# A change to a kernel

A Trainium2 kernel in raw Bass. Each change is traced through the code before it is run; then its result is given, and at the end why.

## The inputs

From the reference program:

~~~python
kernel_name = 'mk_seq_preln_d1_jaxref_r8_0cb931'
~~~

The reference program's inputs, by name, type and shape:

~~~text
L0_attn_x: float32 [4, 512, 128]
L0_attn_W_B: float32 [128, 128]
L0_attn_b_B: float32 [128]
L0_attn_W_C: float32 [128, 128]
L0_attn_b_C: float32 [128]
L0_attn_W_dt1: float32 [128, 32]
L0_attn_b_dt1: float32 [32]
L0_attn_W_dt2: float32 [32, 128]
L0_attn_b_dt2: float32 [128]
L0_attn_omega_base: float32 [128]
L0_attn_D: float32 [128]
L0_attn_W_out: float32 [128, 128]
L0_attn_b_out: float32 [128]
L0_ffn_Wr: float32 [8, 128]
L0_ffn_W1: float32 [8, 512, 128]
L0_ffn_W2: float32 [8, 128, 512]
L0_ffn_W3: float32 [8, 512, 128]
~~~

## The kernel

This version passes the check below. Parts that the changes do not touch are left out, as marked.

~~~python
from contextlib import ExitStack
import math
import numpy as np
import concourse.bass as bass
from concourse import mybir
P = 128
F32 = mybir.dt.float32
F32R = mybir.dt.float32r
BF16 = mybir.dt.bfloat16
I32 = mybir.dt.int32
U32 = mybir.dt.uint32
ALU = mybir.AluOpType
ACT = mybir.ActivationFunctionType
AX = mybir.AxisListType
BATCH, SEQ, DIM = 4, 512, 128
TOKENS = BATCH * SEQ
NT = TOKENS // P
TB = SEQ // P
EXPERTS, FF = 8, 512
NE = EXPERTS - 1
KF = FF // P
TILES = (TOKENS + NE * (P - 1)) // P
REGION = NT
TAIL = TILES - TOKENS // P
SORTED = NE * REGION + TAIL
ROW = DIM + 2
TOKENS_OFF = 2 * TOKENS
EPS = 1e-5
SET_LN_EXP, SET_SILU_SIN = 6, 18
MAGIC = 1.5 * 2.0 ** 23
ZROWS = 2
TWO_PI = 6.283185
def build(nc, x, vecs, b_dt1, rows, w_b, w_c, w_dt1t, w_dt2, w_out, w_rt, w_ff, out, scratch):
    with ExitStack() as ctx:
        def sb(name, shape, dt=F32):
            return ctx.enter_context(nc.sbuf_tensor(name, shape, dt))
        def sem(name):
            return ctx.enter_context(nc.semaphore(name))
        bank = [ctx.enter_context(nc.psum_tensor(f"bank{i}", [P, 512], F32)) for i in range(8)]
        wB, wC, wO = sb("wB", [P, DIM]), sb("wC", [P, DIM]), sb("wO", [P, DIM])
        wd1t, wd2, bd1 = sb("wd1t", [32, DIM]), sb("wd2", [32, DIM]), sb("bd1", [32, 1])
        wdt, bdt = sb("wdt", [P, DIM]), sb("bdt", [P, 1])
        wR = sb("wR", [P, EXPERTS])
        w_e0 = sb("w_e0", [P, 3 * FF])
        stage = sb("stage", [P, 2, 3 * FF])
        vec = sb("vec", [P, 4])
        turn = sb("turn", [P, 1])
        RANKS_AT = TB * EXPERTS
        half_pi = sb("half_pi", [P, 1])
        row = sb("row", [P, 2, DIM])
        ident = sb("ident", [P, P])
# ... lines 52 to 57 left out
        mv = sb("mv", [P, NT, 2])
        rstd, vpe = sb("rstd", [P, NT]), sb("vpe", [P, NT])
# ... lines 60 to 62 left out
        xnT = sb("xnT", [P, TOKENS])
        one = sb("one", [P, SEQ])
# ... lines 65 to 67 left out
        xn2S = sb("xn2S", [P, SEQ])
        pay = sb("pay", [P, NT, ROW])
        sil = sb("sil", [P, 2, FF])
        hT0 = sb("hT0", [P, KF, SEQ])
        y0T = sb("y0T", [P, SEQ])
        y0 = xnT[:].rearrange("p (j d) -> p j d", d=DIM)
# ... lines 74 to 92 left out
        SPLIT = 2 * 3 * FF
        HELD = 5
        with ExitStack() as early:
            def eb(name, shape, dt=F32):
                return early.enter_context(nc.sbuf_tensor(name, shape, dt))
            eb("held", [P, HELD * SPLIT])
            r_pos = eb("r_pos", [P, TOKENS])
            r_log = eb("r_log", [P, TOKENS])
            r_abs, cum, kph, tph = (eb(n, [P, SEQ]) for n in ("r_abs", "cum", "kph", "tph"))
            names = ("nf", "naf", "sn", "cs", "cc", "csn", "mr", "mi", "ret")
            nf, naf, sn, cs, cc, csn, mr, mi, ret = (eb(n, [P, SEQ]) for n in names)
            cont = eb("cont", [P, TOKENS])
            CmT = eb("CmT", [P, TOKENS])
        wx = sb("wx", [P, NE, 2, 3 * FF], F32R)
        xs = sb("xs", [P, 2, ROW])
        xh, xl = sb("xh", [P, 2, P], F32R), sb("xl", [P, 2, P], F32R)
        hN = sb("hN", [P, 2, FF])
        hh, hl = sb("hh", [P, 2, FF], F32R), sb("hl", [P, 2, FF], F32R)
        ys = sb("ys", [P, TILES * DIM])
        s_xb = [sem(f"s_x{b}") for b in range(BATCH)]
        s_w, s_v, s_e0, s_zero, w_hi, w_lo = (sem(n) for n in ("s_w", "s_v", "s_e0", "s_zero", "w_hi", "w_lo"))
        s_st = [sem("s_st0"), sem("s_st1")]
        c_ones, c_id, c_pool, c_dve = sem("c_ones"), sem("c_id"), sem("c_pool"), sem("c_dve")
        zeros_set, seen_set, tok_set = sem("zeros_set"), sem("seen_set"), sem("tok_set")
        wdt_mm, wdt_sb, bdt_sb = sem("wdt_mm"), sem("wdt_sb"), sem("bdt_sb")
        ln1_var, ln1_rstd, dstep = sem("ln1_var"), sem("ln1_rstd"), sem("dstep")
        xn_ready, xn_T, xnT_ready = sem("xn_ready"), sem("xn_T"), sem("xnT_ready")
        dt_mm, b_mm, c_mm = sem("dt_mm"), sem("b_mm"), sem("c_mm")
        pos_done, abs_done, exp_done, log_done = sem("pos_done"), sem("abs_done"), sem("exp_done"), sem("log_done")
        cont_done, cm_done, pstep, base_done = sem("cont_done"), sem("cm_done"), sem("pstep"), sem("base_done")
        nf_done, naf_done, sin_done, cos_done = sem("nf_done"), sem("naf_done"), sem("sin_done"), sem("cos_done")
        ret_done, y_mm, x2_done = sem("ret_done"), sem("y_mm"), sem("x2_done")
        ln2_var, ln2_rstd, xn2_done = sem("ln2_var"), sem("ln2_rstd"), sem("xn2_done")
        xn2S_ready = sem("xn2S_ready")
        xn2_T, xn2T_ready, pay_done, lg_mm = sem("xn2_T"), sem("xn2T_ready"), sem("pay_done"), sem("lg_mm")
        h_mm, sil_done, h_done, down0_mm = sem("h_mm"), sem("sil_done"), sem("h_done"), sem("down0_mm")
        y0T_ready, y0_T = sem("y0T_ready"), sem("y0_T")
# ... lines 130 to 133 left out
        base_out, s_base = sem("base_out"), sem("s_base")
# ... lines 135 to 138 left out
        def batch(t, b):
            return t[:, bass.ds(b * SEQ, SEQ)]
        def tiles(t, b):
            return t[:, bass.ds(b * TB, TB), :]
        def hold(eng):
            eng.wait_ge(c_id, 1)
        scr_tiles = scratch.rearrange("(t p) c -> t p c", p=P)
        block = ctx.enter_context(nc.Block())
        @block.sync
        def _(sp):
            for b in range(BATCH):
                sp.dma_start(xt[:, b * TB:(b + 1) * TB, :],
                             x[b * SEQ:(b + 1) * SEQ, :].rearrange("(j p) d -> p j d", p=P)).then_inc(s_xb[b], 16)
            sp.dma_start(row[:], rows.partition_broadcast(P)).then_inc(s_v, 16)
            sp.wait_ge(s_w, 16 * 8)
            sp.dma_start(w_e0[:], w_ff[:, 0:3 * FF]).then_inc(s_e0, 16)
            def load_expert(e):
                sp.dma_start(stage[:, (e - 1) % 2, :], w_ff[:, e * 3 * FF:(e + 1) * 3 * FF]).then_inc(s_st[(e - 1) % 2], 16)
            load_expert(1)
            load_expert(2)
            sp.wait_ge(zeros_set, 1)
            sp.dma_start(scratch.rearrange("(p t c) d -> p t (c d)", p=P, c=ZROWS),
                         zrow[:].rearrange("p (o c) -> p o c", o=1).to_broadcast([P, SORTED // ZROWS, ZROWS * ROW])).then_inc(s_zero, 16)
            for e in range(3, EXPERTS):
                sp.wait_ge(w_lo, e - 2)
                load_expert(e)
            def load_tile(t, q):
                place = sp.value_load(place_of[0:1, bass.ds(t, 1)], min_val=0, max_val=SORTED - 1)
                sp.dma_start(xs[:, q, :], scr_tiles[bass.ds(place, 1)].rearrange("o p c -> (o p) c")).then_inc(s_xs[q], 16)
            sp.wait_ge(places_ready, 1)
            sp.wait_ge(s_sort, 16 * NT)
            for t in range(2):
                load_tile(t, t)
            sp.wait_ge(base_out, BATCH)
            sp.dma_start(out.rearrange("(j p) d -> p j d", p=P), y0).then_inc(s_base, 16)
            with sp.Fori(1, TILES // 2) as i:
                for q in range(2):
                    t = 2 * i + q
                    sp.wait_ge(xs_T, t - 1)
                    sp.wait_ge(dgate, t - 1)
                    sp.wait_ge(dtok, t - 1)
                    load_tile(t, q)
        @block.gpsimd
        def _(pool):
# ... lines 183 to 189 left out
            pool.affine_select(out=tri[:], in_=ones_bf[:], compare_op=ALU.is_ge, fill=0.0, base=-1,
                               pattern=[[1, P]], channel_multiplier=-1).then_inc(c_pool, 1)
            pool.memset(half_pi[:], math.pi / 2).then_inc(c_pool, 1)
            pool.memset(zrow[:], 0.0).then_inc(zeros_set, 1)
            pool.wait_ge(ln1_var, 1)
            for b in range(BATCH):
                of = slice(b * TB, (b + 1) * TB)
                pool.tensor_tensor(rstd[:, of], vpe[:, of], minus_half[:, of], ALU.pow).then_inc(ln1_rstd, 1)
            pool.iota(eidx[:], pattern=[[0, TB], [1, NE]], base=0, channel_multiplier=0,
                      allow_small_or_imprecise_dtypes=True).then_inc(c_pool, 1)
            pool.iota(starts[:], pattern=[[REGION, NE]], base=0, channel_multiplier=0,
# ... lines 201 to 219 left out
            def low_parts(e):
                pool.wait_ge(w_hi, e)
                pool.tensor_tensor(wx[:, e - 1, 1, :], stage[:, (e - 1) % 2, :],
                                   wx[:, e - 1, 0, :].bitcast(F32), ALU.subtract).then_inc(w_lo, 1)
            def sort_rows(b):
                pool.wait_ge(pay_gate, b + 1)
                pool.wait_ge(pay_done, b + 1)
                pool.wait_ge(pos_ready, b + 1)
                for j in range(b * TB, (b + 1) * TB):
                    pool.indirect_dma_start(scratch, bass.IndirectOffsetOnAxis(pos_i[:, j:j + 1], 0),
                                            pay[:, j, :], None).then_inc(s_sort, 16)
            low_parts(1)
            low_parts(2)
            for b, experts in enumerate(((3,), (4,), (5,), (6, 7))):
                pool.wait_ge(ln2_var, b + 1)
                pool.tensor_tensor(rstd[:, 0:TB], vpe[:, 0:TB], minus_half[:, 0:TB], ALU.pow).then_inc(ln2_rstd, 1)
                if b == 1:
                    pool.wait_ge(tok_set, 1)
                    pool.wait_ge(s_zero, 16)
                if b:
                    sort_rows(b - 1)
                for e in experts:
                    low_parts(e)
            sort_rows(BATCH - 1)
            pool.wait_ge(s_base, 16)
            for t in range(TILES):
                pool.wait_ge(dtok, t + 1)
                pool.wait_ge(dy, t + 1)
                pool.indirect_dma_start(out, bass.IndirectOffsetOnAxis(ytok[:, t:t + 1], 0),
                                        ys[:, t * DIM:(t + 1) * DIM], None, bounds_check=TOKENS - 1,
                                        oob_is_err=False, compute_op=ALU.add).then_inc(s_out, 16)
            pool.wait_ge(s_out, 16 * TILES)
        @block.scalar
        def _(act):
            for dst, src in ((wd1t, w_dt1t), (wd2, w_dt2), (bd1, b_dt1), (vec, vecs), (wB, w_b), (wC, w_c),
                             (wO, w_out), (wR, w_rt)):
                act.dma_start(dst[:], src).then_inc(s_w, 16)
            def load_table(which):
                act.add_instruction(mybir.InstLoadActFuncSet(
                    name=nc.get_next_instruction_name(), act_func_set_id=which, ins=[], outs=[]))
            load_table(SET_LN_EXP)
            act.wait_ge(wdt_mm, 1)
            act.activation(wdt[:], bank[1][:, 0:DIM], ACT.Copy).then_inc(wdt_sb, 1)
            def keep_turned(b, q):
                hold(act)
                act.wait_ge(xn_T, b + 1)
                act.activation(batch(xnT, b), bank[4 * q][:], ACT.Copy).then_inc(xnT_ready, 1)
            def softplus_and_c(b):
                act.wait_ge(dt_mm, b + 1)
                act.wait_ge(bdt_sb, 1)
                act.activation(r_abs[:], bank[1][:], ACT.Abs, bias=bdt[:, 0:1]).then_inc(abs_done, 1)
                hold(act)
                act.wait_ge(abs_done, b + 1)
                act.activation(batch(r_log, b), r_abs[:], ACT.Exp, scale=-1.0).then_inc(exp_done, 1)
                hold(act)
                act.wait_ge(exp_done, b + 1)
                act.activation(batch(r_log, b), batch(r_log, b), ACT.Ln, bias=1.0).then_inc(log_done, 1)
                hold(act)
                act.wait_ge(c_mm, b + 1)
                act.activation(batch(CmT, b), bank[3][:], ACT.Identity, bias=vec[:, 1:2]).then_inc(cm_done, 1)
            keep_turned(0, 0)
            keep_turned(1, 1)
            softplus_and_c(0)
            keep_turned(2, 0)
            softplus_and_c(1)
            keep_turned(3, 1)
            softplus_and_c(2)
            softplus_and_c(3)
            load_table(SET_SILU_SIN)
            def phase(b, first=False):
                act.wait_ge(nf_done, b + 1)
                if not first:
                    act.wait_ge(ret_done, b)
                act.activation(naf[:], nf[:], ACT.Abs).then_inc(naf_done, 1)
                act.activation(sn[:], nf[:], ACT.Sin, scale=-TWO_PI).then_inc(sin_done, 1)
                act.wait_ge(naf_done, b + 1)
                act.activation(cs[:], naf[:], ACT.Sin, scale=-TWO_PI, bias=half_pi[:, 0:1]).then_inc(cos_done, 1)
            def high_parts(e):
                q = (e - 1) % 2
                act.wait_ge(s_st[q], 16 * ((e + 1) // 2))
                act.activation(wx[:, e - 1, 0, :], stage[:, q, :], ACT.Copy).then_inc(w_hi, 1)
# ... lines 301 to 315 left out
            def keep_y0(b):
                act.wait_ge(down0_mm, KF * (b + 1))
                if b:
                    act.wait_ge(y0_T, b)
                act.activation(y0T[:], bank[7][:], ACT.Copy).then_inc(y0T_ready, 1)
            def exponentials(b):
                load_table(SET_LN_EXP)
                act.wait_ge(z_ready, b + 1)
                act.activation(tiles(ex, b), tiles(ex, b), ACT.Exp).then_inc(rt_exp, 1)
                load_table(SET_SILU_SIN)
# ... lines 326 to 397 left out
        @block.tensor
        def _(pe):
            mm = pe.matmul
            pe.wait_ge(s_w, 16 * 8)
            mm(bank[1][:, 0:DIM], wd1t[:], wd2[:], start=True, stop=True)
            mm(bank[1][:, DIM:DIM + 1], wd2[:], bd1[:], start=True, stop=True).then_inc(wdt_mm, 1)
            pe.wait_ge(c_id, 1)
            pe.wait_ge(wdt_sb, 1)
            pe.wait_ge(bdt_sb, 1)
            def turn(b, first=False):
                pe.wait_ge(xn_ready, b + 1)
                if not first:
                    pe.wait_ge(xnT_ready, b - 1)
                for j in range(TB):
                    last = pe.transpose(bank[4 * (b % 2)][:, j * P:(j + 1) * P], xn[:, b * TB + j, :], ident[:])
                last.then_inc(xn_T, 1)
            def project(b, first=False):
                pe.wait_ge(xnT_ready, b + 1)
                if not first:
                    pe.wait_ge(abs_done, b)
                    pe.wait_ge(pos_done, b)
                mm(bank[1][:], wdt[:], batch(xnT, b), start=True, stop=True).then_inc(dt_mm, 1)
                if not first:
                    pe.wait_ge(cont_done, b)
                mm(bank[2][:], wB[:], batch(xnT, b), start=True, stop=True).then_inc(b_mm, 1)
                if not first:
                    pe.wait_ge(cm_done, b)
                mm(bank[3][:], wC[:], batch(xnT, b), start=True, stop=True).then_inc(c_mm, 1)
            for b in range(BATCH):
                turn(b, b < 2)
                if b:
                    project(b - 1, b == 1)
            project(BATCH - 1)
            def out_proj(b, first=False):
                pe.wait_ge(ret_done, b + 1)
                if not first:
                    pe.wait_ge(x2_done, b)
                for j in range(TB):
                    last = mm(bank[4][:, j * DIM:(j + 1) * DIM], ret[:, j * P:(j + 1) * P], wO[:], start=True, stop=True)
                last.then_inc(y_mm, 1)
            def turn2(b, first=False):
                pe.wait_ge(xn2_done, b + 1)
                if not first:
                    pe.wait_ge(xn2S_ready, b)
                for j in range(TB):
                    last = pe.transpose(bank[5][:, j * P:(j + 1) * P], xn2[:, j, :], ident[:])
                last.then_inc(xn2_T, 1)
            def logits(b, first=False):
                pe.wait_ge(xn2S_ready, b + 1)
                if not first:
                    pe.wait_ge(z_ready, b)
                    pe.wait_ge(rank_read, b)
                for j in range(TB):
                    last = mm(bank[6][:, j * EXPERTS:(j + 1) * EXPERTS], xn2S[:, j * P:(j + 1) * P], wR[:], start=True, stop=True)
                last.then_inc(lg_mm, 1)
            def hidden0(b, k):
                if b or k >= 2:
                    pe.wait_ge(h_done, KF * b + k - 1)
                pair = 2 * (k % 2)
                mm(bank[pair][:], w_e0[:, k * P:(k + 1) * P], batch(xn2T, b), start=True, stop=True)
                mm(bank[pair + 1][:], w_e0[:, FF + k * P:FF + (k + 1) * P], batch(xn2T, b), start=True, stop=True).then_inc(h_mm, 1)
            def down0(b, k):
                pe.wait_ge(h_done, KF * b + k + 1)
                if b and k == 0:
                    pe.wait_ge(base_out, b)
                mm(bank[7][:], w_e0[:, 2 * FF + k * DIM:2 * FF + (k + 1) * DIM], hT0[:, k, :],
                   start=(k == 0), stop=(k == KF - 1)).then_inc(down0_mm, 1)
            def turn_y0(b):
                pe.wait_ge(y0T_ready, b + 1)
                for j in range(TB):
                    last = pe.transpose(bank[7][:, j * P:(j + 1) * P], y0T[:, j * P:(j + 1) * P], ident[:])
                last.then_inc(y0_T, 1)
            def ranks(b):
                pe.wait_ge(oh_done, b + 1)
                pe.wait_ge(z_ready, b + 1)
                if b:
                    pe.wait_ge(seen_done, b)
                else:
                    pe.wait_ge(seen_set, 1)
                at = RANKS_AT
                past = seen[:].rearrange("p (o e) -> p o e", o=1).to_broadcast([P, TB, NE])
                mm(bank[6][:, at:at + TB * NE], tri[:], tiles(oh, b), start=True, stop=False)
                mm(bank[6][:, at:at + TB * NE], ones_bf[:], past, start=False, stop=False)
                for j in range(TB - 1):
                    after = oh[:, b * TB + j:b * TB + j + 1, :].to_broadcast([P, TB - 1 - j, NE])
                    last = mm(bank[6][:, at + (j + 1) * NE:at + TB * NE], ones_bf[:], after, start=False, stop=(j == TB - 2))
                if b == BATCH - 1:
                    at += TB * NE
                    mm(bank[6][:, at:at + NE], ones_bf[:], seen[:], start=True, stop=False)
                    for j in range(TB):
                        last = mm(bank[6][:, at:at + NE], ones_bf[:], oh[:, b * TB + j, :], start=False, stop=(j == TB - 1))
                last.then_inc(rank_mm, 1)
            out_proj(0, True)
            turn2(0, True)
            logits(0, True)
            pe.wait_ge(s_e0, 16)
            pe.wait_ge(pos_done, BATCH)
            pe.wait_ge(cont_done, BATCH)
            pe.wait_ge(cm_done, BATCH)
            for b in range(1, BATCH):
                out_proj(b)
                if b >= 2:
# ... lines 500 to 504 left out
                down0(b - 1, 0)
                hidden0(b - 1, 2)
                logits(b)
                down0(b - 1, 1)
                hidden0(b - 1, 3)
                down0(b - 1, 2)
                down0(b - 1, 3)
# ... lines 512 to 525 left out
            PARTS = ((0, 0), (1, 0), (0, 1))
            def weights(e, part, at, n):
                return wx[:, bass.ds(e, 1), part, at:at + n].rearrange("p o n -> p (o n)")
            def up(bk, m, e, t, q):
                for n, (low, part) in enumerate(PARTS):
                    last = mm(bank[bk][:], (xh, xl)[low][:, q, :], weights(e, part, m * FF, FF), start=(n == 0), stop=(n == 2))
                return last
            def expert(t):
                return pe.value_load(expert_of[0:1, bass.ds(t, 1)], min_val=0, max_val=NE - 1)
# ... lines 535 to 586 left out
        def _(dve):
            count = [0]
            def link(ins):
                count[0] += 1
                ins.then_inc(dstep, 1)
                dve.wait_ge(dstep, count[0])
            def statistics(n):
                for j in range(n):
                    last = dve.bn_aggr(mv[:, j, :], st[:, j, :])
                link(last)
                return dve.tensor_scalar(vpe[:, 0:n], mv[:, 0:n, 1:2].rearrange("p n o -> p (n o)"), EPS, None, ALU.add)
            for b in range(BATCH):
                dve.wait_ge(s_xb[b], 16)
                for j in range(b * TB, (b + 1) * TB):
                    last = dve.bn_stats(st[:, j:j + 1, :], xt[:, j:j + 1, :])
            link(last)
            statistics(NT).then_inc(ln1_var, 1)
            dve.wait_ge(wdt_sb, 1)
            dve.tensor_tensor(bdt[:], bank[1][:, DIM:DIM + 1], vec[:, 2:3], ALU.add).then_inc(bdt_sb, 1)
            dve.tensor_scalar(turn[:], vec[:, 3:4], 1.0 / (2.0 * math.pi), None, ALU.mult).then_inc(c_dve, 1)
            def normalise(b):
                dve.wait_ge(ln1_rstd, b + 1)
                for j in range(b * TB, (b + 1) * TB):
                    last = dve.tensor_scalar(xn[:, j, :], xt[:, j, :], mv[:, j, 0:1], rstd[:, j:j + 1],
                                             ALU.subtract, ALU.mult)
                last.then_inc(xn_ready, 1)
            def contents(b):
                dve.wait_ge(abs_done, b + 1)
                dve.tensor_scalar(batch(r_pos, b), bank[1][:], bdt[:, 0:1], 0.0, ALU.add, ALU.max).then_inc(pos_done, 1)
                dve.wait_ge(b_mm, b + 1)
                dve.scalar_tensor_tensor(out=batch(cont, b), in0=bank[2][:], scalar=vec[:, 0:1], in1=batch(xnT, b),
                                         op0=ALU.add, op1=ALU.mult).then_inc(cont_done, 1)
            for b in range(BATCH):
                normalise(b)
            def phases(b):
                dve.wait_ge(log_done, b + 1)
                link(dve.tensor_tensor_scan(cum[:], batch(r_pos, b), batch(r_log, b), 0.0, ALU.add, ALU.add))
                dve.tensor_scalar(tph[:], cum[:], turn[:, 0:1], None, ALU.mult)
                link(dve.tensor_scalar(kph[:], cum[:], turn[:, 0:1], MAGIC, ALU.mult, ALU.add))
                if b:
                    dve.wait_ge(sin_done, b)
                    dve.wait_ge(naf_done, b)
                dve.scalar_tensor_tensor(out=nf[:], in0=kph[:], scalar=MAGIC, in1=tph[:],
                                         op0=ALU.subtract, op1=ALU.subtract).then_inc(nf_done, 1)
            def memory_sin(b):
                dve.wait_ge(sin_done, b + 1)
                link(dve.tensor_tensor(csn[:], batch(cont, b), sn[:], ALU.mult))
                link(dve.tensor_tensor_scan(mi[:], one[:], csn[:], 0.0, ALU.mult, ALU.add))
            def memory_cos(b):
                dve.wait_ge(cos_done, b + 1)
                link(dve.tensor_tensor(cc[:], batch(cont, b), cs[:], ALU.mult))
                link(dve.tensor_tensor_scan(mr[:], one[:], cc[:], 0.0, ALU.mult, ALU.add))
            def retrieve(b):
                link(dve.tensor_tensor(csn[:], mi[:], sn[:], ALU.mult))
                link(dve.tensor_tensor(cc[:], mr[:], cs[:], ALU.mult))
                link(dve.tensor_tensor(mr[:], cc[:], csn[:], ALU.add))
                dve.wait_ge(cm_done, b + 1)
                if b:
                    dve.wait_ge(y_mm, b)
                dve.tensor_tensor(ret[:], mr[:], batch(CmT, b), ALU.mult).then_inc(ret_done, 1)
            def residual(b):
                dve.wait_ge(y_mm, b + 1)
                dve.wait_ge(base_done, b + 1)
                dve.tensor_tensor(tiles(x2, b), bank[4][:].rearrange("p (j d) -> p j d", j=TB), tiles(xt, b),
                                  ALU.add).then_inc(x2_done, 1)
                dve.wait_ge(x2_done, b + 1)
                for j in range(TB):
                    last = dve.bn_stats(st[:, j:j + 1, :], x2[:, b * TB + j:b * TB + j + 1, :])
                link(last)
                statistics(TB).then_inc(ln2_var, 1)
            def normalise2(b):
                dve.wait_ge(ln2_rstd, b + 1)
                if b:
                    dve.wait_ge(xn2_T, b)
                    dve.wait_ge(pay_done, b)
                for j in range(TB):
                    last = dve.tensor_scalar(xn2[:, j, :], x2[:, b * TB + j, :], mv[:, j, 0:1], rstd[:, j:j + 1],
                                             ALU.subtract, ALU.mult)
                last.then_inc(xn2_done, 1)
            def over(t, n):
                return t[:].rearrange("p (j o) -> p j o", o=1).to_broadcast([P, TB, n])
# ... lines 668 to 686 left out
            def count_seen(b):
                link(dve.tensor_reduce(seen_b[:], tiles(oh, b).rearrange("p j e -> p e j"), AX.X, ALU.add))
                dve.tensor_tensor(seen[:], seen[:], seen_b[:], ALU.add).then_inc(seen_done, 1)
# ... lines 690 to 704 left out
            def hidden0(b, k):
                dve.wait_ge(sil_done, KF * b + k + 1)
                if b:
                    dve.wait_ge(down0_mm, KF * (b - 1) + k + 1)
                dve.tensor_tensor(hT0[:, k, :], sil[:, k % 2, :], bank[2 * (k % 2) + 1][:], ALU.mult).then_inc(h_done, 1)
            def add_expert0(b):
                dve.wait_ge(y0_T, b + 1)
                for j in range(TB):
                    last = dve.scalar_tensor_tensor(out=y0[:, b * TB + j, :], in0=bank[7][:, j * P:(j + 1) * P],
                                                    scalar=g0[:, b * TB + j:b * TB + j + 1], in1=x2[:, b * TB + j, :],
                                                    op0=ALU.mult, op1=ALU.add)
                last.then_inc(base_out, 1)
            dve.wait_ge(c_dve, 1)
            dve.wait_ge(c_ones, 4)
            contents(0)
            contents(1)
            phases(0)
            contents(2)
            contents(3)
            memory_sin(0)
# ... lines 725 to 778 left out
            def token(t, q, i):
                dve.wait_ge(s_xs[q], 16 * (i + 1))
                dve.tensor_scalar(ytok[:, bass.ds(t, 1)], xs[:, q, DIM + 1:DIM + 2], float(TOKENS_OFF), None,
                                  ALU.add).then_inc(dtok, 1)
# ... lines 783 to 821 left out
_OUT = (BATCH, SEQ, DIM)
def kernel(**a):
    import concourse.bacc as _bacc
    from concourse.bass_utils import run_bass_kernel_spmd as _run
    def col(v):
        return np.ascontiguousarray(np.asarray(v).reshape(-1, 1))
    w1, w2, w3 = (np.asarray(a["L0_ffn_" + n]) for n in ("W1", "W2", "W3"))
    put = {
        "x": np.asarray(a["L0_attn_x"]).reshape(TOKENS, DIM),
        "vecs": np.concatenate([col(a["L0_attn_" + n]) for n in ("b_B", "b_C", "b_dt2", "omega_base")], axis=1),
        "b_dt1": col(a["L0_attn_b_dt1"]),
        "rows": np.stack([np.asarray(a["L0_attn_D"]), np.asarray(a["L0_attn_b_out"])]),
        "w_b": np.asarray(a["L0_attn_W_B"]),
        "w_c": np.asarray(a["L0_attn_W_C"]),
        "w_dt1t": np.asarray(a["L0_attn_W_dt1"]).T,
        "w_dt2": np.asarray(a["L0_attn_W_dt2"]),
        "w_out": np.asarray(a["L0_attn_W_out"]),
        "w_rt": np.asarray(a["L0_ffn_Wr"]).T,
        "w_ff": np.stack([w1.transpose(2, 0, 1), w3.transpose(2, 0, 1),
                          w2.reshape(EXPERTS, DIM, KF, P).transpose(3, 0, 2, 1).reshape(P, EXPERTS, FF)],
                         axis=2).reshape(P, EXPERTS * 3 * FF),
# ... lines 843 to 845 left out
    for name, v in put.items():
        v = np.ascontiguousarray(v)
        arrays[name + "_in"] = v
        args.append(nc.dram_tensor(name + "_in", v.shape, mybir.dt.from_np(v.dtype), kind="ExternalInput").ap())
    out = nc.dram_tensor("out_0", [TOKENS, DIM], F32, kind="ExternalOutput").ap()
    scratch = nc.dram_tensor("sorted_rows", [SORTED * P, ROW], F32, kind="Internal").ap()
# ... lines 852 to 855 left out
~~~

## The check

Each version is built for the chip and then run in the instruction-level simulator with its race detector on. The run must end, and the outputs must be finite and agree with the reference within bounds. A version can fail by a data race, a semaphore race, a deadlock, NaN or inf, wrong values, a read of memory that it has not written, or a refusal by the build. The simulator fills memory that was never written with NaN and refuses most reads of bytes that still belong to an earlier tile.

## Change 1, to the kernel above

~~~diff
--- before.py
+++ after.py
@@ -12,7 +12,7 @@
 ALU = mybir.AluOpType
 ACT = mybir.ActivationFunctionType
 AX = mybir.AxisListType
-BATCH, SEQ, DIM = 4, 512, 128
+BATCH, SEQ, DIM, DT_RANK = 4, 512, 128, 32
 TOKENS = BATCH * SEQ
 NT = TOKENS // P
 TB = SEQ // P
@@ -30,20 +30,22 @@
 MAGIC = 1.5 * 2.0 ** 23
 ZROWS = 2
 TWO_PI = 6.283185
-def build(nc, x, vecs, b_dt1, rows, w_b, w_c, w_dt1t, w_dt2, w_out, w_rt, w_ff, out, scratch):
+def build(nc, x, rows, w_dt, w_att, w_ff, out, scratch):
     with ExitStack() as ctx:
         def sb(name, shape, dt=F32):
             return ctx.enter_context(nc.sbuf_tensor(name, shape, dt))
         def sem(name):
             return ctx.enter_context(nc.semaphore(name))
         bank = [ctx.enter_context(nc.psum_tensor(f"bank{i}", [P, 512], F32)) for i in range(8)]
-        wB, wC, wO = sb("wB", [P, DIM]), sb("wC", [P, DIM]), sb("wO", [P, DIM])
-        wd1t, wd2, bd1 = sb("wd1t", [32, DIM]), sb("wd2", [32, DIM]), sb("bd1", [32, 1])
+        wd = sb("wd", [DT_RANK, 2 * DIM + 1])
+        wd1t, wd2, bd1 = wd[:, 0:DIM], wd[:, DIM:2 * DIM], wd[:, 2 * DIM:2 * DIM + 1]
         wdt, bdt = sb("wdt", [P, DIM]), sb("bdt", [P, 1])
-        wR = sb("wR", [P, EXPERTS])
+        wa = sb("wa", [P, 3 * DIM + EXPERTS + 4])
+        wB, wC, wO = (wa[:, n * DIM:(n + 1) * DIM] for n in range(3))
+        wR = wa[:, 3 * DIM:3 * DIM + EXPERTS]
+        vec = wa[:, 3 * DIM + EXPERTS:]
         w_e0 = sb("w_e0", [P, 3 * FF])
         stage = sb("stage", [P, 2, 3 * FF])
-        vec = sb("vec", [P, 4])
         turn = sb("turn", [P, 1])
         RANKS_AT = TB * EXPERTS
         half_pi = sb("half_pi", [P, 1])
@@ -99,10 +101,9 @@
             r_pos = eb("r_pos", [P, TOKENS])
             r_log = eb("r_log", [P, TOKENS])
             r_abs, cum, kph, tph = (eb(n, [P, SEQ]) for n in ("r_abs", "cum", "kph", "tph"))
-            names = ("nf", "naf", "sn", "cs", "cc", "csn", "mr", "mi", "ret")
-            nf, naf, sn, cs, cc, csn, mr, mi, ret = (eb(n, [P, SEQ]) for n in names)
+            names = ("nf", "naf", "sn", "cs", "cc", "csn", "mr", "mi", "mis", "ret")
+            nf, naf, sn, cs, cc, csn, mr, mi, mis, ret = (eb(n, [P, SEQ]) for n in names)
             cont = eb("cont", [P, TOKENS])
-            CmT = eb("CmT", [P, TOKENS])
         wx = sb("wx", [P, NE, 2, 3 * FF], F32R)
         xs = sb("xs", [P, 2, ROW])
         xh, xl = sb("xh", [P, 2, P], F32R), sb("xl", [P, 2, P], F32R)
@@ -110,7 +111,7 @@
         hh, hl = sb("hh", [P, 2, FF], F32R), sb("hl", [P, 2, FF], F32R)
         ys = sb("ys", [P, TILES * DIM])
         s_xb = [sem(f"s_x{b}") for b in range(BATCH)]
-        s_w, s_v, s_e0, s_zero, w_hi, w_lo = (sem(n) for n in ("s_w", "s_v", "s_e0", "s_zero", "w_hi", "w_lo"))
+        s_w, s_wd, s_v, s_e0, s_zero, w_hi, w_lo = (sem(n) for n in ("s_w", "s_wd", "s_v", "s_e0", "s_zero", "w_hi", "w_lo"))
         s_st = [sem("s_st0"), sem("s_st1")]
         c_ones, c_id, c_pool, c_dve = sem("c_ones"), sem("c_id"), sem("c_pool"), sem("c_dve")
         zeros_set, seen_set, tok_set = sem("zeros_set"), sem("seen_set"), sem("tok_set")
@@ -119,7 +120,8 @@
         xn_ready, xn_T, xnT_ready = sem("xn_ready"), sem("xn_T"), sem("xnT_ready")
         dt_mm, b_mm, c_mm = sem("dt_mm"), sem("b_mm"), sem("c_mm")
         pos_done, abs_done, exp_done, log_done = sem("pos_done"), sem("abs_done"), sem("exp_done"), sem("log_done")
-        cont_done, cm_done, pstep, base_done = sem("cont_done"), sem("cm_done"), sem("pstep"), sem("base_done")
+        cont_done, pstep, base_done = sem("cont_done"), sem("pstep"), sem("base_done")
+        csn_done, cc_done, mi_done, mis_done = sem("csn_done"), sem("cc_done"), sem("mi_done"), sem("mis_done")
         nf_done, naf_done, sin_done, cos_done = sem("nf_done"), sem("naf_done"), sem("sin_done"), sem("cos_done")
         ret_done, y_mm, x2_done = sem("ret_done"), sem("y_mm"), sem("x2_done")
         ln2_var, ln2_rstd, xn2_done = sem("ln2_var"), sem("ln2_rstd"), sem("xn2_done")
@@ -143,6 +145,7 @@
         def hold(eng):
             eng.wait_ge(c_id, 1)
         scr_tiles = scratch.rearrange("(t p) c -> t p c", p=P)
+        DT_BANK, B_BANK, DOWN0_BANK = (1, 2, 3, 5), (6, 7, 1, 2), (7, 7, 7, 4)
         block = ctx.enter_context(nc.Block())
         @block.sync
         def _(sp):
@@ -150,7 +153,7 @@
                 sp.dma_start(xt[:, b * TB:(b + 1) * TB, :],
                              x[b * SEQ:(b + 1) * SEQ, :].rearrange("(j p) d -> p j d", p=P)).then_inc(s_xb[b], 16)
             sp.dma_start(row[:], rows.partition_broadcast(P)).then_inc(s_v, 16)
-            sp.wait_ge(s_w, 16 * 8)
+            sp.wait_ge(s_w, 16)
             sp.dma_start(w_e0[:], w_ff[:, 0:3 * FF]).then_inc(s_e0, 16)
             def load_expert(e):
                 sp.dma_start(stage[:, (e - 1) % 2, :], w_ff[:, e * 3 * FF:(e + 1) * 3 * FF]).then_inc(s_st[(e - 1) % 2], 16)
@@ -191,9 +194,9 @@
                                pattern=[[1, P]], channel_multiplier=-1).then_inc(c_pool, 1)
             pool.memset(half_pi[:], math.pi / 2).then_inc(c_pool, 1)
             pool.memset(zrow[:], 0.0).then_inc(zeros_set, 1)
-            pool.wait_ge(ln1_var, 1)
             for b in range(BATCH):
                 of = slice(b * TB, (b + 1) * TB)
+                pool.wait_ge(ln1_var, b + 1)
                 pool.tensor_tensor(rstd[:, of], vpe[:, of], minus_half[:, of], ALU.pow).then_inc(ln1_rstd, 1)
             pool.iota(eidx[:], pattern=[[0, TB], [1, NE]], base=0, channel_multiplier=0,
                       allow_small_or_imprecise_dtypes=True).then_inc(c_pool, 1)
@@ -228,14 +231,33 @@
                 for j in range(b * TB, (b + 1) * TB):
                     pool.indirect_dma_start(scratch, bass.IndirectOffsetOnAxis(pos_i[:, j:j + 1], 0),
                                             pay[:, j, :], None).then_inc(s_sort, 16)
+            def turned_contents(b):
+                pool.wait_ge(cont_done, b + 1)
+                pool.wait_ge(sin_done, b + 1)
+                if b:
+                    pool.wait_ge(mi_done, b)
+                    pool.wait_ge(ret_done, b)
+                pool.tensor_tensor(csn[:], batch(cont, b), sn[:], ALU.mult).then_inc(csn_done, 1)
+                pool.wait_ge(cos_done, b + 1)
+                pool.tensor_tensor(cc[:], batch(cont, b), cs[:], ALU.mult).then_inc(cc_done, 1)
+            def retrieved_sin(b):
+                pool.wait_ge(mi_done, b + 1)
+                pool.tensor_tensor(mis[:], mi[:], sn[:], ALU.mult).then_inc(mis_done, 1)
+            turned_contents(0)
+            retrieved_sin(0)
             low_parts(1)
-            low_parts(2)
-            for b, experts in enumerate(((3,), (4,), (5,), (6, 7))):
+            turned_contents(1)
+            for b, experts in enumerate(((2, 3), (4,), (5,), (6, 7))):
                 pool.wait_ge(ln2_var, b + 1)
                 pool.tensor_tensor(rstd[:, 0:TB], vpe[:, 0:TB], minus_half[:, 0:TB], ALU.pow).then_inc(ln2_rstd, 1)
                 if b == 1:
                     pool.wait_ge(tok_set, 1)
                     pool.wait_ge(s_zero, 16)
+                if b == 0:
+                    retrieved_sin(1)
+                elif b + 1 < BATCH:
+                    turned_contents(b + 1)
+                    retrieved_sin(b + 1)
                 if b:
                     sort_rows(b - 1)
                 for e in experts:
@@ -251,40 +273,33 @@
             pool.wait_ge(s_out, 16 * TILES)
         @block.scalar
         def _(act):
-            for dst, src in ((wd1t, w_dt1t), (wd2, w_dt2), (bd1, b_dt1), (vec, vecs), (wB, w_b), (wC, w_c),
-                             (wO, w_out), (wR, w_rt)):
-                act.dma_start(dst[:], src).then_inc(s_w, 16)
+            act.dma_start(wd[:], w_dt).then_inc(s_wd, 16)
+            act.dma_start(wa[:], w_att).then_inc(s_w, 16)
             def load_table(which):
                 act.add_instruction(mybir.InstLoadActFuncSet(
                     name=nc.get_next_instruction_name(), act_func_set_id=which, ins=[], outs=[]))
             load_table(SET_LN_EXP)
             act.wait_ge(wdt_mm, 1)
-            act.activation(wdt[:], bank[1][:, 0:DIM], ACT.Copy).then_inc(wdt_sb, 1)
-            def keep_turned(b, q):
-                hold(act)
+            act.activation(wdt[:], bank[6][:, 0:DIM], ACT.Copy).then_inc(wdt_sb, 1)
+            def keep_turned(b):
                 act.wait_ge(xn_T, b + 1)
-                act.activation(batch(xnT, b), bank[4 * q][:], ACT.Copy).then_inc(xnT_ready, 1)
-            def softplus_and_c(b):
+                act.activation(batch(xnT, b), bank[4 * (b % 2)][:], ACT.Copy).then_inc(xnT_ready, 1)
+            def softplus(b):
                 act.wait_ge(dt_mm, b + 1)
                 act.wait_ge(bdt_sb, 1)
-                act.activation(r_abs[:], bank[1][:], ACT.Abs, bias=bdt[:, 0:1]).then_inc(abs_done, 1)
-                hold(act)
+                act.activation(r_abs[:], bank[DT_BANK[b]][:], ACT.Abs, bias=bdt[:, 0:1]).then_inc(abs_done, 1)
                 act.wait_ge(abs_done, b + 1)
                 act.activation(batch(r_log, b), r_abs[:], ACT.Exp, scale=-1.0).then_inc(exp_done, 1)
-                hold(act)
                 act.wait_ge(exp_done, b + 1)
                 act.activation(batch(r_log, b), batch(r_log, b), ACT.Ln, bias=1.0).then_inc(log_done, 1)
-                hold(act)
-                act.wait_ge(c_mm, b + 1)
-                act.activation(batch(CmT, b), bank[3][:], ACT.Identity, bias=vec[:, 1:2]).then_inc(cm_done, 1)
-            keep_turned(0, 0)
-            keep_turned(1, 1)
-            softplus_and_c(0)
-            keep_turned(2, 0)
-            softplus_and_c(1)
-            keep_turned(3, 1)
-            softplus_and_c(2)
-            softplus_and_c(3)
+            keep_turned(0)
+            keep_turned(1)
+            softplus(0)
+            keep_turned(2)
+            softplus(1)
+            keep_turned(3)
+            softplus(2)
+            softplus(3)
             load_table(SET_SILU_SIN)
             def phase(b, first=False):
                 act.wait_ge(nf_done, b + 1)
@@ -317,7 +332,7 @@
                 act.wait_ge(down0_mm, KF * (b + 1))
                 if b:
                     act.wait_ge(y0_T, b)
-                act.activation(y0T[:], bank[7][:], ACT.Copy).then_inc(y0T_ready, 1)
+                act.activation(y0T[:], bank[DOWN0_BANK[b]][:], ACT.Copy).then_inc(y0T_ready, 1)
             def exponentials(b):
                 load_table(SET_LN_EXP)
                 act.wait_ge(z_ready, b + 1)
@@ -398,47 +413,55 @@
         @block.tensor
         def _(pe):
             mm = pe.matmul
-            pe.wait_ge(s_w, 16 * 8)
-            mm(bank[1][:, 0:DIM], wd1t[:], wd2[:], start=True, stop=True)
-            mm(bank[1][:, DIM:DIM + 1], wd2[:], bd1[:], start=True, stop=True).then_inc(wdt_mm, 1)
+            pe.wait_ge(s_wd, 16)
+            mm(bank[6][:, 0:DIM], wd1t, wd2, start=True, stop=True)
+            mm(bank[6][:, DIM:DIM + 1], wd2, bd1, start=True, stop=True).then_inc(wdt_mm, 1)
             pe.wait_ge(c_id, 1)
-            pe.wait_ge(wdt_sb, 1)
-            pe.wait_ge(bdt_sb, 1)
-            def turn(b, first=False):
+            def turn(b):
                 pe.wait_ge(xn_ready, b + 1)
-                if not first:
+                if b >= 2:
                     pe.wait_ge(xnT_ready, b - 1)
                 for j in range(TB):
                     last = pe.transpose(bank[4 * (b % 2)][:, j * P:(j + 1) * P], xn[:, b * TB + j, :], ident[:])
                 last.then_inc(xn_T, 1)
-            def project(b, first=False):
+            def project_dt(b):
                 pe.wait_ge(xnT_ready, b + 1)
-                if not first:
-                    pe.wait_ge(abs_done, b)
-                    pe.wait_ge(pos_done, b)
-                mm(bank[1][:], wdt[:], batch(xnT, b), start=True, stop=True).then_inc(dt_mm, 1)
-                if not first:
-                    pe.wait_ge(cont_done, b)
-                mm(bank[2][:], wB[:], batch(xnT, b), start=True, stop=True).then_inc(b_mm, 1)
-                if not first:
-                    pe.wait_ge(cm_done, b)
-                mm(bank[3][:], wC[:], batch(xnT, b), start=True, stop=True).then_inc(c_mm, 1)
-            for b in range(BATCH):
-                turn(b, b < 2)
-                if b:
-                    project(b - 1, b == 1)
-            project(BATCH - 1)
+                mm(bank[DT_BANK[b]][:], wdt[:], batch(xnT, b), start=True, stop=True).then_inc(dt_mm, 1)
+            def project_b(b):
+                pe.wait_ge(s_w, 16)
+                if b >= 2:
+                    pe.wait_ge(abs_done, b - 1)
+                    pe.wait_ge(pos_done, b - 1)
+                mm(bank[B_BANK[b]][:], wB, batch(xnT, b), start=True, stop=True).then_inc(b_mm, 1)
+            def project_c(b):
+                mm(bank[5][:], wC, batch(xnT, b), start=True, stop=True).then_inc(c_mm, 1)
+            turn(0)
+            turn(1)
+            pe.wait_ge(wdt_sb, 1)
+            pe.wait_ge(bdt_sb, 1)
+            project_dt(0)
+            turn(2)
+            project_dt(1)
+            project_b(0)
+            turn(3)
+            project_dt(2)
+            project_b(1)
+            project_dt(3)
+            project_b(2)
+            project_b(3)
+            pe.wait_ge(abs_done, BATCH)
+            pe.wait_ge(pos_done, BATCH)
+            project_c(0)
             def out_proj(b, first=False):
                 pe.wait_ge(ret_done, b + 1)
                 if not first:
                     pe.wait_ge(x2_done, b)
                 for j in range(TB):
-                    last = mm(bank[4][:, j * DIM:(j + 1) * DIM], ret[:, j * P:(j + 1) * P], wO[:], start=True, stop=True)
+                    last = mm(bank[4][:, j * DIM:(j + 1) * DIM], ret[:, j * P:(j + 1) * P], wO, start=True, stop=True)
                 last.then_inc(y_mm, 1)
             def turn2(b, first=False):
                 pe.wait_ge(xn2_done, b + 1)
-                if not first:
-                    pe.wait_ge(xn2S_ready, b)
+                pe.wait_ge(ret_done, b + 1)
                 for j in range(TB):
                     last = pe.transpose(bank[5][:, j * P:(j + 1) * P], xn2[:, j, :], ident[:])
                 last.then_inc(xn2_T, 1)
@@ -448,7 +471,7 @@
                     pe.wait_ge(z_ready, b)
                     pe.wait_ge(rank_read, b)
                 for j in range(TB):
-                    last = mm(bank[6][:, j * EXPERTS:(j + 1) * EXPERTS], xn2S[:, j * P:(j + 1) * P], wR[:], start=True, stop=True)
+                    last = mm(bank[6][:, j * EXPERTS:(j + 1) * EXPERTS], xn2S[:, j * P:(j + 1) * P], wR, start=True, stop=True)
                 last.then_inc(lg_mm, 1)
             def hidden0(b, k):
                 if b or k >= 2:
@@ -458,14 +481,17 @@
                 mm(bank[pair + 1][:], w_e0[:, FF + k * P:FF + (k + 1) * P], batch(xn2T, b), start=True, stop=True).then_inc(h_mm, 1)
             def down0(b, k):
                 pe.wait_ge(h_done, KF * b + k + 1)
-                if b and k == 0:
-                    pe.wait_ge(base_out, b)
-                mm(bank[7][:], w_e0[:, 2 * FF + k * DIM:2 * FF + (k + 1) * DIM], hT0[:, k, :],
+                if k == 0:
+                    if b == BATCH - 1:
+                        pe.wait_ge(x2_done, BATCH)
+                    elif b:
+                        pe.wait_ge(base_out, b)
+                mm(bank[DOWN0_BANK[b]][:], w_e0[:, 2 * FF + k * DIM:2 * FF + (k + 1) * DIM], hT0[:, k, :],
                    start=(k == 0), stop=(k == KF - 1)).then_inc(down0_mm, 1)
             def turn_y0(b):
                 pe.wait_ge(y0T_ready, b + 1)
                 for j in range(TB):
-                    last = pe.transpose(bank[7][:, j * P:(j + 1) * P], y0T[:, j * P:(j + 1) * P], ident[:])
+                    last = pe.transpose(bank[DOWN0_BANK[b]][:, j * P:(j + 1) * P], y0T[:, j * P:(j + 1) * P], ident[:])
                 last.then_inc(y0_T, 1)
             def ranks(b):
                 pe.wait_ge(oh_done, b + 1)
@@ -490,10 +516,9 @@
             out_proj(0, True)
             turn2(0, True)
             logits(0, True)
+            project_c(1)
             pe.wait_ge(s_e0, 16)
-            pe.wait_ge(pos_done, BATCH)
             pe.wait_ge(cont_done, BATCH)
-            pe.wait_ge(cm_done, BATCH)
             for b in range(1, BATCH):
                 out_proj(b)
                 if b >= 2:
@@ -505,6 +530,8 @@
                 down0(b - 1, 0)
                 hidden0(b - 1, 2)
                 logits(b)
+                if b + 1 < BATCH:
+                    project_c(b + 1)
                 down0(b - 1, 1)
                 hidden0(b - 1, 3)
                 down0(b - 1, 2)
@@ -590,34 +617,43 @@
                 count[0] += 1
                 ins.then_inc(dstep, 1)
                 dve.wait_ge(dstep, count[0])
-            def statistics(n):
-                for j in range(n):
+            def statistics(of):
+                for j in range(of.start, of.stop):
                     last = dve.bn_aggr(mv[:, j, :], st[:, j, :])
                 link(last)
-                return dve.tensor_scalar(vpe[:, 0:n], mv[:, 0:n, 1:2].rearrange("p n o -> p (n o)"), EPS, None, ALU.add)
-            for b in range(BATCH):
+                return dve.tensor_scalar(vpe[:, of], mv[:, of, 1:2].rearrange("p n o -> p (n o)"), EPS, None, ALU.add)
+            def statistics1(b):
                 dve.wait_ge(s_xb[b], 16)
+                of = slice(b * TB, (b + 1) * TB)
                 for j in range(b * TB, (b + 1) * TB):
                     last = dve.bn_stats(st[:, j:j + 1, :], xt[:, j:j + 1, :])
-            link(last)
-            statistics(NT).then_inc(ln1_var, 1)
-            dve.wait_ge(wdt_sb, 1)
-            dve.tensor_tensor(bdt[:], bank[1][:, DIM:DIM + 1], vec[:, 2:3], ALU.add).then_inc(bdt_sb, 1)
-            dve.tensor_scalar(turn[:], vec[:, 3:4], 1.0 / (2.0 * math.pi), None, ALU.mult).then_inc(c_dve, 1)
+                link(last)
+                statistics(of).then_inc(ln1_var, 1)
             def normalise(b):
                 dve.wait_ge(ln1_rstd, b + 1)
                 for j in range(b * TB, (b + 1) * TB):
                     last = dve.tensor_scalar(xn[:, j, :], xt[:, j, :], mv[:, j, 0:1], rstd[:, j:j + 1],
                                              ALU.subtract, ALU.mult)
                 last.then_inc(xn_ready, 1)
+            def positive(b):
+                dve.wait_ge(abs_done, b + 1)
+                dve.tensor_scalar(batch(r_pos, b), bank[DT_BANK[b]][:], bdt[:, 0:1], 0.0, ALU.add, ALU.max).then_inc(pos_done, 1)
             def contents(b):
-                dve.wait_ge(abs_done, b + 1)
-                dve.tensor_scalar(batch(r_pos, b), bank[1][:], bdt[:, 0:1], 0.0, ALU.add, ALU.max).then_inc(pos_done, 1)
                 dve.wait_ge(b_mm, b + 1)
-                dve.scalar_tensor_tensor(out=batch(cont, b), in0=bank[2][:], scalar=vec[:, 0:1], in1=batch(xnT, b),
+                dve.scalar_tensor_tensor(out=batch(cont, b), in0=bank[B_BANK[b]][:], scalar=vec[:, 0:1], in1=batch(xnT, b),
                                          op0=ALU.add, op1=ALU.mult).then_inc(cont_done, 1)
-            for b in range(BATCH):
-                normalise(b)
+            statistics1(0)
+            statistics1(1)
+            normalise(0)
+            statistics1(2)
+            normalise(1)
+            dve.wait_ge(wdt_sb, 1)
+            dve.wait_ge(s_w, 16)
+            dve.tensor_tensor(bdt[:], bank[6][:, DIM:DIM + 1], vec[:, 2:3], ALU.add).then_inc(bdt_sb, 1)
+            dve.tensor_scalar(turn[:], vec[:, 3:4], 1.0 / (2.0 * math.pi), None, ALU.mult).then_inc(c_dve, 1)
+            statistics1(3)
+            normalise(2)
+            normalise(3)
             def phases(b):
                 dve.wait_ge(log_done, b + 1)
                 link(dve.tensor_tensor_scan(cum[:], batch(r_pos, b), batch(r_log, b), 0.0, ALU.add, ALU.add))
@@ -629,21 +665,22 @@
                 dve.scalar_tensor_tensor(out=nf[:], in0=kph[:], scalar=MAGIC, in1=tph[:],
                                          op0=ALU.subtract, op1=ALU.subtract).then_inc(nf_done, 1)
             def memory_sin(b):
-                dve.wait_ge(sin_done, b + 1)
-                link(dve.tensor_tensor(csn[:], batch(cont, b), sn[:], ALU.mult))
-                link(dve.tensor_tensor_scan(mi[:], one[:], csn[:], 0.0, ALU.mult, ALU.add))
+                dve.wait_ge(csn_done, b + 1)
+                if b:
+                    dve.wait_ge(mis_done, b)
+                dve.tensor_tensor_scan(mi[:], one[:], csn[:], 0.0, ALU.mult, ALU.add).then_inc(mi_done, 1)
             def memory_cos(b):
-                dve.wait_ge(cos_done, b + 1)
-                link(dve.tensor_tensor(cc[:], batch(cont, b), cs[:], ALU.mult))
+                dve.wait_ge(cc_done, b + 1)
                 link(dve.tensor_tensor_scan(mr[:], one[:], cc[:], 0.0, ALU.mult, ALU.add))
             def retrieve(b):
-                link(dve.tensor_tensor(csn[:], mi[:], sn[:], ALU.mult))
                 link(dve.tensor_tensor(cc[:], mr[:], cs[:], ALU.mult))
-                link(dve.tensor_tensor(mr[:], cc[:], csn[:], ALU.add))
-                dve.wait_ge(cm_done, b + 1)
+                dve.wait_ge(mis_done, b + 1)
+                link(dve.tensor_tensor(mr[:], cc[:], mis[:], ALU.add))
+                dve.wait_ge(c_mm, b + 1)
                 if b:
                     dve.wait_ge(y_mm, b)
-                dve.tensor_tensor(ret[:], mr[:], batch(CmT, b), ALU.mult).then_inc(ret_done, 1)
+                dve.scalar_tensor_tensor(out=ret[:], in0=bank[5][:], scalar=vec[:, 1:2], in1=mr[:],
+                                         op0=ALU.add, op1=ALU.mult).then_inc(ret_done, 1)
             def residual(b):
                 dve.wait_ge(y_mm, b + 1)
                 dve.wait_ge(base_done, b + 1)
@@ -653,7 +690,7 @@
                 for j in range(TB):
                     last = dve.bn_stats(st[:, j:j + 1, :], x2[:, b * TB + j:b * TB + j + 1, :])
                 link(last)
-                statistics(TB).then_inc(ln2_var, 1)
+                statistics(slice(0, TB)).then_inc(ln2_var, 1)
             def normalise2(b):
                 dve.wait_ge(ln2_rstd, b + 1)
                 if b:
@@ -710,15 +747,19 @@
             def add_expert0(b):
                 dve.wait_ge(y0_T, b + 1)
                 for j in range(TB):
-                    last = dve.scalar_tensor_tensor(out=y0[:, b * TB + j, :], in0=bank[7][:, j * P:(j + 1) * P],
+                    last = dve.scalar_tensor_tensor(out=y0[:, b * TB + j, :], in0=bank[DOWN0_BANK[b]][:, j * P:(j + 1) * P],
                                                     scalar=g0[:, b * TB + j:b * TB + j + 1], in1=x2[:, b * TB + j, :],
                                                     op0=ALU.mult, op1=ALU.add)
                 last.then_inc(base_out, 1)
             dve.wait_ge(c_dve, 1)
             dve.wait_ge(c_ones, 4)
+            positive(0)
+            phases(0)
+            positive(1)
             contents(0)
+            positive(2)
             contents(1)
-            phases(0)
+            positive(3)
             contents(2)
             contents(3)
             memory_sin(0)
@@ -828,15 +869,12 @@
     w1, w2, w3 = (np.asarray(a["L0_ffn_" + n]) for n in ("W1", "W2", "W3"))
     put = {
         "x": np.asarray(a["L0_attn_x"]).reshape(TOKENS, DIM),
-        "vecs": np.concatenate([col(a["L0_attn_" + n]) for n in ("b_B", "b_C", "b_dt2", "omega_base")], axis=1),
-        "b_dt1": col(a["L0_attn_b_dt1"]),
         "rows": np.stack([np.asarray(a["L0_attn_D"]), np.asarray(a["L0_attn_b_out"])]),
-        "w_b": np.asarray(a["L0_attn_W_B"]),
-        "w_c": np.asarray(a["L0_attn_W_C"]),
-        "w_dt1t": np.asarray(a["L0_attn_W_dt1"]).T,
-        "w_dt2": np.asarray(a["L0_attn_W_dt2"]),
-        "w_out": np.asarray(a["L0_attn_W_out"]),
-        "w_rt": np.asarray(a["L0_ffn_Wr"]).T,
+        "w_dt": np.concatenate([np.asarray(a["L0_attn_W_dt1"]).T, np.asarray(a["L0_attn_W_dt2"]),
+                                col(a["L0_attn_b_dt1"])], axis=1),
+        "w_att": np.concatenate([np.asarray(a["L0_attn_" + n]) for n in ("W_B", "W_C", "W_out")]
+                                + [np.asarray(a["L0_ffn_Wr"]).T]
+                                + [col(a["L0_attn_" + n]) for n in ("b_B", "b_C", "b_dt2", "omega_base")], axis=1),
         "w_ff": np.stack([w1.transpose(2, 0, 1), w3.transpose(2, 0, 1),
                           w2.reshape(EXPERTS, DIM, KF, P).transpose(3, 0, 2, 1).reshape(P, EXPERTS, FF)],
                          axis=2).reshape(P, EXPERTS * 3 * FF),
~~~

### Trace

1. The diff, in order.
 - Constants and `build` signature: DT_RANK = 32. `wd` [32,257] replaces wd1t/wd2/bd1, and `wa` [128,396] replaces wB/wC/wO/wR/vec.
 - Early buffers: adds `mis` (512 floats), drops `CmT` (2048 floats).
 - Semaphores: adds s_wd, csn_done, cc_done, mi_done, mis_done; drops cm_done.
 - Bank tables: DT (1,2,3,5), B (6,7,1,2), DOWN0 (7,7,7,4).
 - SP: s_w wait becomes 16.
 - Pool: ln1_var waited per batch; `turned_contents` and `retrieved_sin` added; low_parts(2) moved.
 - ACT: two DMAs; wdt copied from bank 6; `hold` calls and the CmT copy removed.
 - PE: wdt product in bank 6, projections split, C projection in bank 5, changed waits in turn2 and down0.
 - DVE: statistics per batch, positive and contents split, products moved to Pool, ret reads bank 5.
 - Host: concatenated `w_dt` and `w_att`.

2. Do packed columns agree with the host? w_dt is W_dt1.T (128), W_dt2 (128), b_dt1 (1) = 257. w_att is 3*128 + 8 + 4 = 396; `vec` starts at 392 in order b_B, b_C, b_dt2, omega. The uses 0:1, 1:2, 2:3, 3:4 match. The order of arguments matches the new signature in the printed part; the call itself is left out.

3. Who loads them before a read? PE waits s_wd 16 for the wdt product. project_b waits s_w 16 before wB, and wC, wO, wR follow on PE. DVE waits s_w 16 before vec. Each semaphore has one DMA, so 16 means landed.

4. Early overlay, in floats: held 15360, r_pos to 17408, r_log to 19456, r_abs/cum/kph/tph to 21504, ten 512s to 26624, cont to 28672. wx is 7*3072 = 21504, so its boundary is unchanged. xs 260, xh and xl 512, hN/hh/hl 3072, ys 22*128 = 2816 end at 28164. Space shrinks. The new Pool accesses to csn, cc, mi, mis all precede ret_done 4 through csn_done, cc_done and mis_done; tile loads follow all 16 sorts, after that.

5. Layer norm 1: can Pool read vpe early? statistics1(b) links bn_stats, links bn_aggr, then increments ln1_var to b+1; Pool waits b+1; normalise(b) waits ln1_rstd b+1. DVE order 0, 1, normalise 0, 2, normalise 1 never awaits a later batch. The later residual rewrite of vpe[:,0:4] follows ln1_rstd.

6. Bank 6: the PE product is read by ACT, then by DVE after wdt_sb. project_b(0) rewrites it after PE waited wdt_sb and bdt_sb. contents(0) reads it; logits(0) rewrites it after xn2S_ready 1. That chain runs back through ret_done 1, cc_done 1 and cont_done 1, so the read is finished.

7. Banks 1, 2, 3, 5, 7. dt(0..3) go to 1, 2, 3, 5. `positive` waits abs_done, so ACT and DVE never read one bank together. project_b(2) to bank 1 waits abs 1, pos 1; project_b(3) to bank 2 waits abs 2, pos 2. project_c(0) to bank 5 waits abs 4, pos 4. project_b(1) is the first user of bank 7; down0(0) follows cont_done 4. hidden0 uses 0..3 after cont_done 4, pos_done 4 and xnT_ready 4. No overlap.

8. Bank 5 alternates between C projection and turn2. retrieve(0) reads it, ret_done 1, turn2(0) writes; logits(0) waits xn2S_ready 1, project_c(1) writes, retrieve(1) waits c_mm 2. Middle trip: turn2(1) waits ret_done 2; logits(1) waits xn2S_ready 2 before project_c(2). Last: turn2(3) waits ret_done 4. The dropped xn2S_ready wait in turn2(b) is supplied by logits(b-1). The keep_norm body is left out; the earlier turn2 depended on the same semaphore for the same overwrite.

9. xnT and y0 share bytes, and C projections now run late. Could add_expert0(b) overwrite batch b before project_c(b)? project_c(b) is issued after logits(b-1); y0_T b+1 comes from later PE matmuls. The Trainium skill's TensorE page states that matmuls complete in program order, so y0_T b+1 implies project_c(b) has ended.

10. csn and cc. Trip 0: cont 1, sin 1, write csn; cos 1, write cc. Trip b waits mi_done b (csn consumed) and ret_done b (DVE's cc product consumed). mi is overwritten only after mis_done b. sn and cs are overwritten by phase(b) after ret_done b, which follows mis_done b and cc_done b. mis(b) is rewritten only after mi_done b+1, whose csn required ret_done b. All are closed. retrieve: mr is linked, cc linked, mis waited; the last product has PSUM in0 and SBUF in1, one PSUM tensor, legal on VectorE. Pool operands are all SBUF.

11. Does removing hold(act) expose anything? r_abs: Ln(b) lies after exp_done b+1, before Abs(b+1). half_pi: its memset precedes ln1_rstd in Pool order, same partitions, and ACT reaches phase through xn_ready and PE/DVE semaphores. It closes.

12. Start-up deadlock? PE: turn 0, 1, dt0, turn 2, dt1, b0, turn 3, dt2, b1, dt3, b2, b3. ACT: keep 0, 1, softplus 0, keep 2, softplus 1, keep 3. dt2 needs keep 2, which needs dt_mm 1; dt3 needs keep 3, which needs dt_mm 2. DVE: positive(3) needs dt_mm 4, issued ahead of b2. No cycle.

13. Steady state: Pool does turned(1) before ln2_var 1, needing sin_done 2, hence ret_done 1 and nf_done 2. It then gives ln2_rstd 1 and takes mi_done 2. At b=1 it serves ln2_var 2 before turned(2). This suits a DVE order of retrieve, residual, then next memory_sin, with retrieve(b+1) after normalise2(b). low_parts(2) now follows mi_done 2, so w_lo 2 and the load of expert 4 come later. ACT calls (left out) and DVE calls past memory_sin(0) (left out) decide whether a cycle exists; printed lines show none.

14. Batch 3 moves to bank 4. down0(3,0) waits x2_done 4, so residual(3) has read the bank. keep_y0, turn_y0 and add_expert0 all use the table. y0T reuse waits y0_T 3. Whether the first expert tile reuses bank 4 or 7 early lies in left-out lines.

15. Weighing: the riskiest new access is bank 5 sharing, closed by `pe.wait_ge(ret_done, b + 1)` in turn2 and the xn2S_ready wait in logits ahead of project_c. Residual risks are a cycle through unseen DVE/ACT order and bank 4 against the first tiles. Nothing printed fails, so a pass is forecast.

Verdict before the run: it passes the check (chance of passing: 77 in 100).

### Result

The version failed with a data race.

~~~text
RaceCondition: Single-core race (core 0)
READ(r_pos) without proper synchronization with prior op WRITE(r_pos) which is DVE instruction #55, but this READ is only synchronized with DVE instructions through #46.
Prior Instruction I-1915 : DVE TensorScalarPtr wait:S[abs_done]>=1 out=[dt.float32@r_pos_set:[[2048, 128], [1, 512]]] in=[dt.float32@bank1_set:[[512, 128], [1, 512]], dt.float32@bdt_set:[[1, 128], [1, 1]], 0] op0=AluOpType.add reverse0=False op1=AluOpType.max reverse1=False apply_transpose=False is_tensor_scalar_addr=False is_scalar_tensor_tensor=False is_tensor_tensor_scan=False negate_second_output=False  update:S[pos_done]++1
Current Instruction I-1917 : DVE TensorScalarPtr wait:S[log_done]>=1 out=[dt.float32@cum_set:[[512, 128], [1, 512]]] in=[dt.float32@r_pos_set:[[2048, 128], [1, 512]], 0, dt.float32@r_log_set:[[2048, 128], [1, 512]]] op0=AluOpType.add reverse0=False op1=AluOpType.add reverse1=False apply_transpose=False is_tensor_scalar_addr=False is_scalar_tensor_tensor=True is_tensor_tensor_scan=True negate_second_output=False  update:S[dstep]++1
~~~

## Trying a fix

The message says that the scan of `phases(0)`, which waits `log_done` 1 and writes `cum`, reads `r_pos` while DVE instruction #55, the write by `positive(0)`, may be unfinished; DVE is synchronized only with its own instructions through #46. Before the change `contents(1)` stood between them: its `b_mm` 2 came from PE after `pos_done` 1. The change puts `phases(0)` directly after `positive(0)`. `log_done` 1 comes from ACT, which waits for nothing of `positive(0)`, and queue order does not finish a DVE write before the next DVE read. A repair can supply `pos_done` b+1 before the scan. A wait inside `phases` serves every batch, whereas moving `contents(1)` back would undo the new order. The other printed DVE readers have a link, a Pool reply or another wait.

~~~diff
--- before.py
+++ after.py
@@ -657,4 +657,5 @@
             def phases(b):
                 dve.wait_ge(log_done, b + 1)
+                dve.wait_ge(pos_done, b + 1)
                 link(dve.tensor_tensor_scan(cum[:], batch(r_pos, b), batch(r_log, b), 0.0, ALU.add, ALU.add))
                 dve.tensor_scalar(tph[:], cum[:], turn[:, 0:1], None, ALU.mult)
~~~

`positive(b)` raises `pos_done` to b+1 on completion, so the scan now follows the write of its own slice. Later increments come in DVE order after the counted ones. No deadlock follows if, as is likely, every `positive(b)` precedes its `phases(b)`; the printed `positive` calls end before `memory_sin(0)`. What remains is a second fault in the left-out order of DVE and ACT calls, or the first expert tiles on bank 4. A pass is more likely than not. Chance of passing: 80 in 100.

The patched version passed the check.

The patched version passed, not run on a chip, so the missing `pos_done` wait was the fault. The wait cures it and keeps the new order. It lets the scan start only after `positive(0)` ends, which is needed; for `phases(1)` it repeats what `b_mm` 4 gives. Moving `contents(1)` back "would undo the new order" and would not help either: `project_b(1)` waits for no `pos_done`. The order of the later `phases` calls was guessed. A `dve.wait_ge(pos_done, 1)` directly after `positive(0)` would also serve.

## Why change 1 failed

A read needs an ordering that starts at the completion of the write it depends on, even on the same engine. The check's message applies this rule, and the Trainium skill's VectorE page says that the DRAIN does not make a same-engine read-after-write safe. It measured a tail read and a scalar operand, not a scan from column 0, so harm on a chip is possible but unclear here. Before the change, `pe.wait_ge(pos_done, b)` ahead of the dt product protected the pair.

The trace in hindsight. The trace's forecast was wrong because no step followed `r_pos` from writer to reader. Step 1 noted "positive and contents split", and step 7 checked `positive` only for bank conflicts: "`positive` waits abs_done, so ACT and DVE never read one bank together". Step 12 counted its waits only for deadlock. Step 7 also dealt with the removed `pe.wait_ge(pos_done, b)` only as a guard on bank reuse.

`phases(1)` is different: the printed `contents(3)` before it waits `b_mm` 4, and `project_b(3)` had waited `pos_done` 2. Step 13's "printed lines show none" concerned cycles and holds, but step 15's "Nothing printed fails" does not. The sums in step 4 recount correctly.

To carry over. When a change splits a DVE function, reorders its calls or gives a product its own PSUM bank, trace each SBUF result to its first reader on the same engine, and check which removed bank-reuse wait had ordered that pair through another engine.
